# A change to a kernel

A Trainium2 kernel in raw Bass. Each change is traced through the code before it is run; then its result is given, and at the end why.

## The inputs

From the reference program:

~~~python
kernel_name = 'mk_adj_preln_d2_adj_r2_510ff8'
_drawn_inputs = setup_inputs
def setup_inputs(seed: int=0):
    np.random.seed(seed)
    _w = jnp.asarray
    def _rec_inputs():
        import jax
        import jax.numpy as jnp
        _gk = jax.random.key(seed)
        x = -0.000929 + 1 * jax.random.normal(jax.random.fold_in(_gk, 1), (4096, 128), jnp.float32)
        _a = jax.random.bernoulli(jax.random.fold_in(_gk, 2), 0.00390625, (4096, 4096))
        _a = jnp.logical_or(_a, jnp.eye(4096, dtype=bool))
        _af = _a.astype(jnp.float32)
        _af = _af * jax.random.uniform(jax.random.fold_in(_gk, 3), (4096, 4096), jnp.float32, 0.05, 1)
        adj = _af
        return (x, adj)
    x, adj = _rec_inputs()
    def _L0_gnn_setup():
        import jax, jax.numpy as jnp
        import numpy as np
        N = 4096
        H = 128
        key = jax.random.key(seed)
        k_x, k_A, k_W = jax.random.split(key, 3)
        x = jax.random.normal(k_x, (N, H), dtype=jnp.float32)
        A = jax.random.uniform(k_A, (N, N), dtype=jnp.float32)
        alpha = jnp.array([0.5], dtype=jnp.float32)
        bound = 1.0 / np.sqrt(H)
        W = jax.random.uniform(k_W, (H, H), dtype=jnp.float32, minval=-bound, maxval=bound)
        b = jnp.zeros((H,), dtype=jnp.float32)
        t = jnp.zeros((1,), dtype=jnp.float32)
        return {'t': t, 'x': x, 'A': A, 'alpha': alpha, 'W': W, 'b': b}
    _L0_gnn_all = _L0_gnn_setup()
    _L0_gnn_in = {k: v for k, v in _L0_gnn_all.items() if k in ('t', 'alpha', 'W', 'b')}
    del _L0_gnn_all
    def _L1_gnn_setup():
        import jax, jax.numpy as jnp
        import numpy as np
        def _lap_mul(A, x):
            d = 1.0 / jnp.sqrt(jnp.sum(A, axis=-1))
            return d[:, None] * (A @ (d[:, None] * x))
        key = jax.random.key(seed)
        k1, k2, k3, k4, k5, k6 = jax.random.split(key, 6)
        N, D_IN, D_OUT = (2048, 128, 128)
        x = jax.random.normal(k1, (N, D_IN), dtype=jnp.float32)
        A = jax.random.uniform(k2, (N, N), dtype=jnp.float32)
        s1 = 1.0 / np.sqrt(D_IN)
        W1 = jax.random.uniform(k3, (D_IN, D_OUT), minval=-s1, maxval=s1, dtype=jnp.float32)
        b1 = jax.random.uniform(k4, (D_OUT,), minval=-s1, maxval=s1, dtype=jnp.float32)
        W2 = jax.random.uniform(k5, (D_IN, D_OUT), minval=-s1, maxval=s1, dtype=jnp.float32)
        b2 = jax.random.uniform(k6, (D_OUT,), minval=-s1, maxval=s1, dtype=jnp.float32)
        return {'x': x, 'A': A, 'W1': W1, 'b1': b1, 'W2': W2, 'b2': b2, 'sigma': 1, 'k': 4}
    _L1_gnn_all = _L1_gnn_setup()
    _L1_gnn_in = {k: v for k, v in _L1_gnn_all.items() if k in ('W1', 'b1', 'W2', 'b2')}
    del _L1_gnn_all
    return {'x': x, 'adj': adj, 'L0_gnn_t': _L0_gnn_in['t'], 'L0_gnn_alpha': _L0_gnn_in['alpha'], 'L0_gnn_W': _L0_gnn_in['W'], 'L0_gnn_b': _L0_gnn_in['b'], 'L1_gnn_W1': _L1_gnn_in['W1'], 'L1_gnn_b1': _L1_gnn_in['b1'], 'L1_gnn_W2': _L1_gnn_in['W2'], 'L1_gnn_b2': _L1_gnn_in['b2']}
def setup_inputs(seed=0):
    import zlib
    import numpy as np
    out = dict(_drawn_inputs(seed))
    spreads = {'L0_gnn_b': (0.0, 0.1)}
    factors = {'L1_gnn_b1': 2.767}
    for name, (base, spread) in spreads.items():
        noise = np.random.default_rng([zlib.crc32(name.encode()), seed]).standard_normal(out[name].shape)
        drawn = base * np.exp(spread * noise) if base else spread * noise
        out[name] = jnp.asarray(drawn.astype(out[name].dtype))
    for name, factor in factors.items():
        out[name] = (out[name] * factor).astype(out[name].dtype)
    return out
~~~

## The kernel

This version passes the check below. Parts that the changes do not touch are left out, as marked.

~~~python
from contextlib import ExitStack
import concourse.bass as bass
from concourse import mybir
F32 = mybir.dt.float32
F32R = mybir.dt.float32r
U32 = mybir.dt.uint32
ALU = mybir.AluOpType
ACT = mybir.ActivationFunctionType
AX = mybir.AxisListType
P = 128
CHUNK = 512
K = CHUNK // P
SLOTS = 4
NEAR = 4
TOP = 8
LN_EPS = 1e-5
SIM_EPS = 1e-10
LEAK = 0.1
DMA = 16
def graph_layers(nc, x_d, at_d, alpha_d, wt_d, b_d, w1_d, b1_d, w2_d, b2_d, ident_d, out_d, u_d):
    N, H = x_d.shape
    TILES = N // P
    CHUNKS = N // CHUNK
    GROUPS = TILES // K
    LAPS = GROUPS // SLOTS
    SWEEP = CHUNKS * GROUPS
    PAIRS = CHUNKS // 2
# ... lines 28 to 31 left out
    with ExitStack() as ctx:
        def sb(name, shape, dt=F32):
            return ctx.enter_context(nc.sbuf_tensor(name, shape, dt))
        def sem(name):
            return ctx.enter_context(nc.semaphore(name))
        x_sb = sb("x_sb", [P, TILES, P])
        h1 = sb("h1", [P, TILES, P])
        ring = sb("ring", [P, SLOTS, K, CHUNK])
        ident = sb("ident", [P, P])
        ones = sb("ones", [P, P])
        zeros = sb("zeros", [P, CHUNK])
# ... lines 43 to 58 left out
        d2_col = sb("d2_col", [P, TILES])
        sq_col = sb("sq_col", [P, TILES])
        sim = sb("sim", [P, TILES, NEAR])
        near = sb("near", [P, TILES, NEAR], U32)
# ... lines 63 to 74 left out
        feat_now = sb("feat_now", [P, K, P])
        z_hi_now = sb("z_hi_now", [P, K, P], F32R)
        z_lo_now = sb("z_lo_now", [P, K, P], F32R)
        pick = sb("pick", [P, P], F32R)
# ... lines 79 to 81 left out
        dist = sb("dist", [P, K, NEAR])
        sim_sum = sb("sim_sum", [P, K])
        sim_deg = sb("sim_deg", [P, K])
        idx_now = sb("idx_now", [P, 2, K * NEAR], U32)
        KB = 1024
        arena = sb("arena", [P, 112 * KB // 4])
        arena_at = nc.sbuf_base - 112 * KB
        def region(name, offset, shape, dt=F32):
            return nc.alloc_sbuf_tensor_at(name, shape, dt, offset=arena_at + offset * KB)
        h_t = region("h_t", 32, [P, N])
        acc = region("acc", 48, [P, K, CHUNK])
        feat_a = region("feat_a", 64, [P, TILES, P])
        feat_b = [region(f"feat_b_{x}", o, [P, TILES, P], F32R) for x, o in (("hi", 0), ("lo", 16))]
        a_parts2 = [region(f"a2_{x}", o, [P, 2, K, CHUNK], F32R) for x, o in (("hi", 80), ("lo", 96))]
        z_hi = region("z_hi", 32, [P, N], F32R)
        z_lo = region("z_lo", 48, [P, N], F32R)
        z_norm = region("z_norm", 64, [P, N], F32R)
        rows = region("rows", 0, [P, 2, N])
        feat_c = [region(f"feat_c_{x}", o, [P, TILES, P], F32R) for x, o in (("hi", 80), ("lo", 96))]
        a_parts3 = [region(f"a3_{x}", o, [P, 2, K, CHUNK], F32R) for x, o in (("hi", 0), ("lo", 16))]
        gathered = region("gathered", 32, [P, 2, K * NEAR, P])
        y_all = region("y_all", 48, [P, N])
        near_sum = region("near_sum", 64, [P, K, P])
        out_sb = region("out_sb", 68, [P, 2, K, P])
        psum = ctx.enter_context(nc.psum_tensor("psum", [P, 8, CHUNK], F32))
        BANK_W, BANK_DEG, BANK_T, BANK_Q = 2, 3, 4, 5
        BANK_PAIRS = 4
        ps_w = psum[:, BANK_W, :].rearrange("p (k f) -> p k f", k=K)
# ... lines 110 to 113 left out
        small_in = [sem(f"small_in{i}") for i in range(8)]
        load_done = [sem(f"load_done{s}") for s in range(SLOTS)]
        pe_groups = sem("pe_groups")
        dve_groups = sem("dve_groups")
        hi_ready = sem("hi_ready")
        tile_in = [sem(f"tile_in{k}") for k in range(K)]
        tile_used = sem("tile_used")
        unread = sem("unread")
        consts = sem("consts")
# ... lines 123 to 130 left out
        y_kept = sem("y_kept")
        near_psum = sem("near_psum")
        y3_ready = sem("y3_ready")
        w_ready = sem("w_ready")
        w_used = sem("w_used")
# ... lines 136 to 142 left out
        zt_psum = sem("zt_psum")
        zt_split = sem("zt_split")
        z_done = sem("z_done")
        q_psum = sem("q_psum")
        q_split = sem("q_split")
        q_done = sem("q_done")
        z_staged = sem("z_staged")
        pair_ready = sem("pair_ready")
        pair_free = sem("pair_free")
# ... lines 152 to 157 left out
        feat_ready = sem("feat_ready")
        feat_c_ready = sem("feat_c_ready")
        u_stored = sem("u_stored")
        idx_ready = sem("idx_ready")
        rows_in = [[sem(f"rows_in{s}_{k}") for k in range(K)] for s in range(2)]
        rows_scaled = sem("rows_scaled")
        near_ready = sem("near_ready")
        b2_added = sem("b2_added")
        stored = [sem(f"stored{s}") for s in range(2)]
        def free_at_first(eng, *whats):
            for what in whats:
                eng.sem_inc(what, 1)
        EARLY = 2
        NEAR_AT = 4
        at_tiles = at_d.rearrange("c g p (k n) -> g k p c n", k=K)
        def tiles(t, c):
            return t[:, bass.ds(c * K, K)] if not isinstance(c, int) else t[:, c * K:(c + 1) * K]
        def tile_at(t, i):
            return t[:, bass.ds(i, 1)] if not isinstance(i, int) else t[:, i:i + 1]
        def cols(t, c):
            return t[:, bass.ds(c * CHUNK, CHUNK)] if not isinstance(c, int) else t[:, c * CHUNK:(c + 1) * CHUNK]
        def over_features(v):
# ... lines 180 to 182 left out
        def wait_apart(eng, what, value):
            eng.wait_ge(what, value)
            eng.sem_inc(unread, 1)
        def tiles_of(d, c):
            return tiles(d, c)
        def early_tile(k):
            return ring[:, SLOTS // 2 + k // 2, (k % 2) * EARLY:(k % 2 + 1) * EARLY, :]
        def arrived(eng, sweep, c, g):
            before = sweep * CHUNKS * LAPS - (EARLY * LAPS if sweep == 2 else 0)
            eng.wait_ge(load_done[g % SLOTS], (c * LAPS + (g // SLOTS + 1 + before)) * DMA)
        def split_count(sweep, c, g):
            return c * GROUPS + (g + 1 + ((sweep - 1) * SWEEP - (EARLY * GROUPS if sweep == 2 else 0)))
        block = ctx.enter_context(nc.Block())
        @block.sync
        def _(sp):
            for g in range(GROUPS):
                sp.dma_start(x_sb[:, g * K:(g + 1) * K, :], x_tiles[:, g * K:(g + 1) * K, :]).then_inc(x_in, DMA)
            def load(sweep, c, g):
                n = c * GROUPS + g + (sweep * SWEEP - (EARLY * GROUPS if sweep == 2 else 0))
                if sweep == 0 and (not isinstance(n, int) or n >= SLOTS):
                    sp.wait_ge(pe_groups, n - SLOTS + 1)
                if sweep == 1 and isinstance(n, int) and n - SLOTS < SWEEP:
                    sp.wait_ge(pe_groups, n - SLOTS + 1)
                if not isinstance(n, int) or n >= SLOTS:
                    sp.wait_ge(dve_groups, n - SLOTS + 1)
                sp.dma_start(ring[:, g % SLOTS].rearrange("p k n -> p (k n)"),
                             at_d[c, g]).then_inc(load_done[g % SLOTS], DMA)
            for sweep in range(2):
                for g in range(GROUPS):
                    load(sweep, 0, g)
                with sp.Fori(1, CHUNKS) as c:
                    for g in range(GROUPS):
                        load(sweep, c, g)
            def load_tiles(i, first):
                for k in range(K):
                    if not first:
                        sp.wait_ge(tile_used, i * K + k + 1 - K)
                    sp.dma_start(early_tile(k), at_tiles[i, k][:, 0:EARLY, :]).then_inc(tile_in[k], DMA)
            sp.wait_ge(dve_groups, 2 * SWEEP)
            load_tiles(0, True)
            with sp.Fori(1, GROUPS) as i:
                load_tiles(i, False)
            for g in range(GROUPS):
                if g % SLOTS == SLOTS // 2 and g < SLOTS:
                    sp.wait_ge(tile_used, TILES)
                load(2, EARLY, g)
            with sp.Fori(EARLY + 1, CHUNKS) as c:
                for g in range(GROUPS):
                    load(2, c, g)
        @block.tensor
        def _(pe):
            def transposes(g):
# ... lines 235 to 239 left out
                last.then_inc(ht_psum, 1)
            def stream(sweep, c, par, feat, between):
                first = isinstance(c, int) and c == 0
                for g in range(GROUPS):
                    if sweep == 0 and first:
                        transposes(g)
                    arrived(pe, sweep, c, g)
                    for k in range(K):
                        t = g * K + k
                        last = nc.tensor.matmul(psum[:, par, :], feat[:, t, :], ring[:, g % SLOTS, k, :],
                                                start=(t == 0), stop=(t == TILES - 1))
                    last.then_inc(pe_groups, 1)
                    if between is not None:
                        between(g)
            def stream_parts(sweep, c, par, feat, a_parts, between):
                for g in range(GROUPS):
                    if sweep == 1 and isinstance(c, int) and c == 0:
                        pe.wait_ge(feat_b_ready, g + 2)
                    if sweep == 2 and g == 0:
                        pe.wait_ge(y_kept, c - 1)
                    if sweep == 2 and isinstance(c, int) and c == EARLY:
                        pe.wait_ge(feat_c_ready, g + 1)
                    pe.wait_ge(hi_ready, split_count(sweep, c, g))
                    for k in range(K):
                        for m in range(2):
                            nc.tensor.matmul(psum[:, par, :], feat[m][:, g * K + k, :], a_parts[0][:, g % 2, k, :],
                                             start=(g == k == m == 0), stop=False)
                    pe.wait_ge(dve_groups, split_count(sweep, c, g) + SWEEP)
                    for k in range(K):
                        last = nc.tensor.matmul(psum[:, par, :], feat[0][:, g * K + k, :], a_parts[1][:, g % 2, k, :],
                                                start=False, stop=(g == GROUPS - 1 and k == K - 1))
                    last.then_inc(pe_groups, 1)
                    if between is not None:
                        between(g)
            def weights(n, rhs):
                pe.wait_ge(w_used, n + 1)
                for k in range(K):
                    last = nc.tensor.matmul(ps_w[:, k, :], prod_t[:, k * P:(k + 1) * P], rhs[:, :], start=True, stop=True)
                return last
            def finish1(c, g):
                if g == 1:
                    pe.wait_ge(y1_ready, c + 1)
                    weights(c, wt)
                    for k in range(K):
                        last = nc.tensor.matmul(ps_deg[:, k:k + 1], deg_part[:, k * P:(k + 1) * P], ones[:, 0:1], start=True, stop=True)
                    last.then_inc(w_ready, 1)
            def finish2(c, g):
                if g == 0:
                    pe.wait_ge(y_ready, c + 1)
                    weights(c + CHUNKS, w1).then_inc(w_ready, 1)
                if g == 3:
                    pe.wait_ge(z_ready, c + 1)
                    pe.wait_ge(z_done, c + 1)
                    for k in range(K):
                        last = nc.tensor.transpose(ps_t[:, k * P:(k + 1) * P], norm[:, k, :], ident[:, :])
                    last.then_inc(zt_psum, 1)
                if g == 5:
                    pe.wait_ge(zt_split, c + 1)
                    pe.wait_ge(q_done, c + 1)
                    nc.tensor.matmul(ps_q, ones[:, :], z_sq_t[:, :], start=True, stop=True).then_inc(q_psum, 1)
            def turn_near(c):
                pe.wait_ge(near_ready, c + 1)
                pe.wait_ge(y3_ready, c + 1)
                for k in range(K):
                    last = nc.tensor.transpose(ps_t[:, k * P:(k + 1) * P], near_sum[:, k, :], ident[:, :])
                last.then_inc(near_psum, 1)
            def weigh3(c):
                pe.wait_ge(y3_ready, c + 2)
                weights(c + 2 * CHUNKS, w2).then_inc(w_ready, 1)
            def finish3(c, g, near_at):
                if g == 2:
                    weigh3(c - 3)
                if g == near_at:
                    turn_near(c - 2)
            def first3(g):
                if g == 0:
                    turn_near(0)
                finish3(3, g, GROUPS - 1)
            free_at_first(pe, zt_psum, q_psum, near_psum)
            def run_sweep(stream, before, finish):
                stream(0, 0, before)
                with pe.Fori(0, CHUNKS // 2 - 1) as i:
                    for j in range(1, 3):
                        stream(i * 2 + j, j % 2, lambda g, c=i * 2 + j: finish(c, g))
                stream(CHUNKS - 1, 1, lambda g: finish(CHUNKS - 1, g))
            for i in range(1, 8):
                pe.wait_ge(small_in[i], DMA)
            pe.wait_ge(consts, 1)
            run_sweep(lambda c, par, b: stream(0, c, par, feat_a, b), None, lambda c, g: finish1(c - 1, g))
            run_sweep(lambda c, par, b: stream_parts(1, c, par, feat_b, a_parts2, b),
                      lambda g: finish1(CHUNKS - 1, g), lambda c, g: finish2(c - 1, g))
            for g in range(GROUPS):
                finish2(CHUNKS - 1, g)
            pe.wait_ge(z_done, CHUNKS + 1)
            pe.wait_ge(q_done, CHUNKS + 1)
            pe.wait_ge(w_used, 2 * CHUNKS + 1)
            for b in range(EARLY):
                nc.tensor.matmul(psum[:, b, :], zeros[:, 0:P], zeros[:, :], start=True, stop=False, skip_group_check=True)
            def early(i, k):
                pe.wait_ge(feat_ready, i + 1)
                pe.wait_ge(tile_in[k], (i + 1) * DMA)
                for b in range(EARLY):
                    last = nc.tensor.matmul(psum[:, b, :], feat_now[:, k, :], early_tile(k)[:, b, :],
                                            start=False, stop=False, skip_group_check=True)
                last.then_inc(tile_used, 1)
            def distances(i, lag):
                for k in range(K):
                    pe.wait_ge(z_staged, i * K + (k + 1))
                    for q in range(PAIRS):
                        pe.wait_ge(pair_free, (i * K + k) * PAIRS + (q + 1))
                        parts = ((pick[:, :], z_norm), (z_hi_now[:, k, :], z_hi), (z_hi_now[:, k, :], z_lo),
                                 (z_lo_now[:, k, :], z_hi))
                        for m, (lhs, rhs) in enumerate(parts):
                            for b in range(2):
                                last = nc.tensor.matmul(psum[:, BANK_PAIRS + 2 * (q % 2) + b, :], lhs, cols(rhs, 2 * q + b),
                                                        start=(m == 0), stop=(m == len(parts) - 1))
                        last.then_inc(pair_ready, 1)
                    if lag:
                        early(i - 2, k)
            for i in range(2):
                distances(i, False)
            with pe.Fori(2, GROUPS) as i:
                distances(i, True)
            for i in range(GROUPS - 2, GROUPS):
                for k in range(K):
                    early(i, k)
            pe.wait_ge(pair_free, TILES * PAIRS + 2)
            pe.wait_ge(y_kept, EARLY)
            stream_parts(2, EARLY, 0, feat_c, a_parts3, None)
            stream_parts(2, EARLY + 1, 1, feat_c, a_parts3, first3)
            with pe.Fori(EARLY // 2 + 1, CHUNKS // 2) as i:
                for par in range(2):
                    stream_parts(2, i * 2 + par, par, feat_c, a_parts3, lambda g, c=i * 2 + par: finish3(c, g, NEAR_AT + 1))
            weigh3(CHUNKS - 3)
            for c in range(CHUNKS - 2, CHUNKS):
                turn_near(c)
                weigh3(c)
        @block.scalar
        def _(act):
            for i, (to, of) in enumerate(((alpha, alpha_d), (ident, ident_d), (wt, wt_d), (w1, w1_d), (w2, w2_d),
                                          (b_row, b_d), (b1_row, b1_d), (b2_row, b2_d))):
                act.dma_start(to[:, :], of).then_inc(small_in[i], DMA)
            free_at_first(act, h1_ready, sq_ready)
            for par in range(2):
                act.sem_inc(stored[par], DMA)
            def h_of(g):
                act.wait_ge(h_norm, g + 1)
                nc.scalar.activation(feat_a[:, g * K:(g + 1) * K, :], h1[:, g * K:(g + 1) * K, :], ACT.Relu).then_inc(h_ready, 1)
            def ht_of(g):
                act.wait_ge(ht_psum, g + 1)
                nc.scalar.activation(cols(h_t, g), psum[:, BANK_T + g % 2, :], ACT.Copy, scale=beta[:, 0:1]).then_inc(ht_ready, 1)
            for g in range(GROUPS):
                h_of(g)
# ... lines 393 to 395 left out
            def features(c):
# ... lines 397 to 402 left out
                act.drain()
                nc.scalar.activation(tiles(feat_b[0], c), feat_now[:, :, :], ACT.Copy).then_inc(h1_ready, 1)
            with act.Fori(0, CHUNKS - 1) as c:
                features(c)
            def upper(sweep, c, g, a_parts):
                act.wait_ge(pe_groups, split_count(sweep, c, g) + (SWEEP - 2))
                arrived(act, sweep, c, g)
                nc.scalar.activation(a_parts[0][:, g % 2], ring[:, g % SLOTS], ACT.Copy).then_inc(hi_ready, 1)
# ... lines 411 to 450 left out
            def rows_of(i, before):
                for k in range(K):
                    act.wait_ge(row_free, i * K + (k + 1))
                    for half_row in range(2):
                        for q in range(half_row * PAIRS // 2, (half_row + 1) * PAIRS // 2):
                            wait_apart(act, pair_ready, (i * K + k) * PAIRS + (q + 1))
                            nc.scalar.activation(rows[:, k % 2, q * 2 * CHUNK:(q + 1) * 2 * CHUNK],
                                                 psum[:, BANK_PAIRS + 2 * (q % 2):BANK_PAIRS + 2 * (q % 2) + 2, :].rearrange("p b n -> p (b n)"),
                                                 ACT.Relu, scale=-2.0, bias=tile_at(sq_col, i * K + k)).then_inc(pair_free, 1)
                        act.drain()
                        part = rows[:, k % 2, half_row * N // 2:(half_row + 1) * N // 2]
# ... lines 462 to 468 left out
            similarities(GROUPS - 1, True)
            def keep(c, par):
                nc.scalar.activation(cols(y_all, c), psum[:, par, :], ACT.Copy).then_inc(y_kept, 1)
            def store_out(c, slot):
                act.wait_ge(w_used, c + (2 * CHUNKS + 2))
                act.dma_start(tiles_of(out_tiles, c), out_sb[:, slot]).then_inc(stored[slot], DMA)
            def scale_rows(c, par, uses, k):
                wait_apart(act, rows_in[par][k], uses * (NEAR * DMA) + NEAR * DMA)
                for j in range(NEAR):
                    row = gathered[:, par, k * NEAR + j, :]
                    last = nc.scalar.activation(row, row, ACT.Copy, scale=tile_at(sim, c * K + k)[:, 0, j:j + 1])
                last.then_inc(rows_scaled, 1)
            def chunk3(c, par, uses, before, store, slot, near_at):
                for g in range(GROUPS):
                    upper(2, c, g, a_parts3)
                    if g == 1 and before is not None:
                        act.wait_ge(pe_groups, split_count(2, c, g) + (SWEEP - 2))
                        keep(c - 1, before)
                    for k in range(K):
                        if g == min(near_at - 3 + k, near_at - 1):
                            scale_rows(c - EARLY, par, uses, k)
                    if g == GROUPS - 1 and store is not None:
                        store_out(store, slot)
            act.wait_ge(tile_used, TILES)
            act.wait_ge(row_free, TILES + 2)
            for b in range(EARLY):
                keep(b, b)
            chunk3(EARLY, 0, 0, None, None, None, GROUPS)
            chunk3(EARLY + 1, 1, 0, 0, 0, 0, GROUPS - 2)
            with act.Fori(EARLY // 2 + 1, CHUNKS // 2) as i:
                chunk3(i * 2, 0, i - 1, 1, i * 2 - 3, 1, NEAR_AT)
                chunk3(i * 2 + 1, 1, i - 1, 0, i * 2 - 2, 0, NEAR_AT)
            for k in range(K):
                scale_rows(CHUNKS - 2, 0, CHUNKS // 2 - 1, k)
            act.wait_ge(pe_groups, split_count(2, CHUNKS - 1, GROUPS - 1) + SWEEP)
            keep(CHUNKS - 1, 1)
            store_out(CHUNKS - 3, 1)
            for k in range(K):
                scale_rows(CHUNKS - 1, 1, CHUNKS // 2 - 1, k)
            for c in range(CHUNKS - 2, CHUNKS):
                store_out(c, c % 2)
            for slot in range(2):
                act.wait_ge(stored[slot], (CHUNKS // 2 + 1) * DMA)
        @block.vector
        def _(dve):
            free_at_first(dve, w_used, z_done, q_done, y3_ready, feat_b_ready)
            dve.wait_ge(x_in, GROUPS * DMA)
            for t in range(TILES):
                nc.vector.bn_stats(stats[:, t, :], x_sb[:, t, :])
# ... lines 518 to 520 left out
            dve.drain()
            nc.vector.tensor_scalar(var_eps[:, :], mean_var[:, :, 1], LN_EPS, None, ALU.add).then_inc(var_ready, 1)
            dve.wait_ge(small_in[0], DMA)
            nc.vector.tensor_scalar(beta[:, :], alpha[:, :], -1.0, 1.0, ALU.mult, ALU.add)
            dve.wait_ge(rstd_ready, 1)
# ... lines 526 to 608 left out
            def lower(sweep, c, g, a_parts):
                dve.wait_ge(hi_ready, split_count(sweep, c, g))
                nc.vector.tensor_tensor(a_parts[1][:, g % 2], ring[:, g % SLOTS], a_parts[0][:, g % 2].bitcast(F32),
                                        ALU.subtract).then_inc(dve_groups, 1)
# ... lines 613 to 651 left out
            dve.sem_inc(row_free, 2)
            def search(i, before):
                dve.drain()
                for k in range(K):
                    wait_apart(dve, row_ready, i * K + (k + 1))
                    nc.vector.max(top8[:, k, :], rows[:, k % 2, :])
                    dve.drain()
                    nc.vector.max_index(idx8[:, k, :], top8[:, k, :], rows[:, k % 2, :]).then_inc(row_free, 1)
                    if k == 2 and before:
                        degrees(i - 1)
                dve.drain()
                nc.vector.tensor_copy(tiles(near, i), idx8[:, :, 0:NEAR])
                nc.vector.tensor_scalar(dist_in[:, :, :], top8[:, :, 0:NEAR], -1.0, SIM_EPS, ALU.mult, ALU.add).then_inc(dist_wanted, 1)
            def degrees(i):
                dve.wait_ge(sim_ready, i + 1)
                nc.vector.tensor_reduce(sim_sum[:, :], tiles(sim, i), AX.X, ALU.add)
                dve.drain()
                nc.vector.tensor_tensor(sim_deg[:, :], sim_sum[:, :], tiles(deg, i), ALU.add).then_inc(deg2_wanted, 1)
            search(0, False)
            with dve.Fori(1, GROUPS) as i:
                search(i, True)
            degrees(GROUPS - 1)
            def lay_indices(c, par):
                nc.vector.tensor_copy(idx_now[:, par, :].rearrange("p (k j) -> p k j", k=K), tiles(near, c)).then_inc(idx_ready, 1)
            def near_sums(c, par):
                dve.wait_ge(rows_scaled, c * K + K)
                dve.wait_ge(near_psum, c + 1)
                rows_at = gathered[:, par].rearrange("p (k j) f -> p k j f", k=K)
                nc.vector.tensor_tensor(rows_at[:, :, 0:2], rows_at[:, :, 0:2], rows_at[:, :, 2:4], ALU.add)
                dve.drain()
                nc.vector.tensor_tensor(near_sum[:, :, :], rows_at[:, :, 0], rows_at[:, :, 1], ALU.add).then_inc(near_ready, 1)
            def product(c):
                dve.wait_ge(y_kept, c + 1)
                dve.wait_ge(w_ready, c + 2 * CHUNKS)
                dve.wait_ge(near_psum, c + 2)
                nc.vector.tensor_tensor(prod_t[:, :], ps_t, cols(y_all, c), ALU.add).then_inc(y3_ready, 1)
            def outputs(c, par, uses):
                dve.wait_ge(w_ready, c + (2 * CHUNKS + 1))
                dve.wait_ge(stored[par], uses * DMA)
                for k in range(K):
                    last = nc.vector.scalar_tensor_tensor(out=out_sb[:, par, k, :], in0=ps_w[:, k, :], scalar=tile_at(d2_col, c * K + k),
                                                          in1=tile_at(x_sb, c * K + k)[:, 0, :], op0=ALU.mult, op1=ALU.add)
                last.then_inc(w_used, 1)
            def chunk3(c, par, out_uses, near_at):
                for g in range(GROUPS):
                    lower(2, c, g, a_parts3)
                    if g == 1 and out_uses is not None:
                        product(c - 3)
                    if g == 5 and out_uses is not None:
                        outputs(c - 3, 1 - par, out_uses)
                    if g == near_at:
                        near_sums(c - EARLY, par)
                        dve.drain()
                        lay_indices(c, par)
            dve.wait_ge(b2_added, GROUPS)
            dve.drain()
            for par in range(2):
                lay_indices(par, par)
            chunk3(EARLY, 0, None, GROUPS - 1)
            chunk3(EARLY + 1, 1, 1, GROUPS - 2)
            with dve.Fori(EARLY // 2 + 1, CHUNKS // 2) as i:
                chunk3(i * 2, 0, i - 1, NEAR_AT)
                chunk3(i * 2 + 1, 1, i, NEAR_AT)
            near_sums(CHUNKS - 2, 0)
            product(CHUNKS - 3)
            outputs(CHUNKS - 3, 1, CHUNKS // 2 - 1)
            product(CHUNKS - 2)
            outputs(CHUNKS - 2, 0, CHUNKS // 2)
            near_sums(CHUNKS - 1, 1)
            product(CHUNKS - 1)
            outputs(CHUNKS - 1, 1, CHUNKS // 2)
        @block.gpsimd
        def _(pool):
            nc.gpsimd.memset(neg_half[:, :], -0.5)
# ... lines 726 to 732 left out
            pool.drain()
            nc.gpsimd.memset(ones[:, :], 1.0).then_inc(consts, 1)
            pool.wait_ge(var_ready, 1)
            nc.gpsimd.tensor_tensor(rstd0[:, :], var_eps[:, :], neg_half[:, :], ALU.pow).then_inc(rstd_ready, 1)
            with pool.Fori(0, CHUNKS) as c:
                pool.wait_ge(pow_wanted, c + 1)
                nc.gpsimd.tensor_tensor(pow_out[:, :, :], pow_in[:, :, :],
                                        neg_half[:, 0:2 * K].rearrange("p (a k) -> p a k", a=2), ALU.pow).then_inc(pow_ready, 1)
# ... lines 741 to 744 left out
            def roots(i):
                pool.wait_ge(dist_wanted, i + 1)
                nc.gpsimd.tensor_tensor(dist[:, :, :], dist_in[:, :, :], half[:, :, :], ALU.pow).then_inc(dist_ready, 1)
            def scaled(i, first):
                pool.wait_ge(deg2_wanted, i + 1)
                nc.gpsimd.tensor_tensor(tiles(d2_col, i), sim_deg[:, :], neg_half[:, 0:K], ALU.pow)
                pool.drain()
                if not first:
                    pool.wait_ge(tile_used, i * K)
                    pool.wait_ge(u_stored, i * DMA)
                nc.gpsimd.tensor_tensor(feat_now[:, :, :], tiles(h1, i), over_features(tiles(d2_col, i)),
                                        ALU.mult).then_inc(feat_ready, 1)
                pool.drain()
                pool.dma_start(tiles_of(u_tiles, i), feat_now[:, :, :]).then_inc(u_stored, DMA)
                nc.gpsimd.tensor_copy(tiles(feat_c[0], i), feat_now[:, :, :])
                pool.drain()
                nc.gpsimd.tensor_tensor(tiles(feat_c[1], i), feat_now[:, :, :], tiles(feat_c[0], i).bitcast(F32),
                                        ALU.subtract).then_inc(feat_c_ready, 1)
            def add_b2(i):
                nc.gpsimd.tensor_tensor(tiles(x_sb, i), tiles(x_sb, i), over_tiles(b2_row[:, :]), ALU.add).then_inc(b2_added, 1)
            def step(i, before):
                add_b2(i)
                for k in range(K):
                    pool.wait_ge(pair_ready, (i * K + k + 1) * PAIRS)
                    stage(i + 1, k)
                if before:
                    scaled(i - 1, before == "first")
                roots(i)
            pool.wait_ge(small_in[7], DMA)
            pool.wait_ge(z_done, CHUNKS + 1)
            for k in range(K):
                stage(0, k)
# ... lines 777 to 782 left out
            roots(GROUPS - 1)
            scaled(GROUPS - 1, False)
            pool.wait_ge(u_stored, GROUPS * DMA)
            with pool.Fori(0, CHUNKS // 2) as i:
                for par in range(2):
                    wait_apart(pool, idx_ready, i * 2 + (par + 1))
                    for m in range(K * NEAR):
                        nc.gpsimd.indirect_dma_start(
                            out=gathered[:, par, m, :], out_offset=None, in_=u_d,
                            in_offset=bass.IndirectOffsetOnAxis(ap=idx_now[:, par, m:m + 1], axis=0)).then_inc(rows_in[par][m // NEAR], DMA)
def kernel(x, adj, L0_gnn_t, L0_gnn_alpha, L0_gnn_W, L0_gnn_b, L1_gnn_W1, L1_gnn_b1, L1_gnn_W2, L1_gnn_b2):
    import numpy as np
    import concourse.bacc as bacc
# ... lines 796 to 811 left out
    ins = [nc.dram_tensor(f"in_{k}", a.shape, mybir.dt.from_np(a.dtype), kind="ExternalInput").ap() for k, a in arrays.items()]
    out = nc.dram_tensor("out", (n, h), F32, kind="ExternalOutput").ap()
    scratch = nc.dram_tensor("scaled_features", (n, h), F32, kind="Internal").ap()
# ... lines 815 to 818 left out
~~~

## The check

Each version is built for the chip and then run in the instruction-level simulator with its race detector on. The run must end, and the outputs must be finite and agree with the reference within bounds. A version can fail by a data race, a semaphore race, a deadlock, NaN or inf, wrong values, a read of memory that it has not written, or a refusal by the build. The simulator fills memory that was never written with NaN and refuses most reads of bytes that still belong to an earlier tile. The race detector takes semaphore waits and drains, with what follows from them, as order. Queue order serves between TensorE's matmuls and transposes, except in the row-tile case below; on another engine it does not order a compute instruction's write after an earlier compute instruction's read, whatever the distance. It also counts as data races, when nothing orders them, two engines on one PSUM bank and 32-partition quadrant, reads included; two matmuls from different row tiles of one tiling mode into one bank and quadrant; and two Pool instructions in which different Q7 cores both read or both write the same 16 partitions, the cores being counted from each operand's start partition. A wait on an engine's compute instruction covers its earlier compute instructions. Most reads of SBUF or PSUM bytes last written under another tensor's name are refused, padding included.

## Change 1, to the kernel above

~~~diff
--- before.py
+++ after.py
@@ -12,6 +12,7 @@
 K = CHUNK // P
 SLOTS = 4
 NEAR = 4
+ROW_SLOTS = 3
 TOP = 8
 LN_EPS = 1e-5
 SIM_EPS = 1e-10
@@ -82,7 +83,7 @@
         dist = sb("dist", [P, K, NEAR])
         sim_sum = sb("sim_sum", [P, K])
         sim_deg = sb("sim_deg", [P, K])
-        idx_now = sb("idx_now", [P, 2, K * NEAR], U32)
+        idx_now = sb("idx_now", [P, ROW_SLOTS, K * NEAR], U32)
         KB = 1024
         arena = sb("arena", [P, 112 * KB // 4])
         arena_at = nc.sbuf_base - 112 * KB
@@ -99,10 +100,10 @@
         rows = region("rows", 0, [P, 2, N])
         feat_c = [region(f"feat_c_{x}", o, [P, TILES, P], F32R) for x, o in (("hi", 80), ("lo", 96))]
         a_parts3 = [region(f"a3_{x}", o, [P, 2, K, CHUNK], F32R) for x, o in (("hi", 0), ("lo", 16))]
-        gathered = region("gathered", 32, [P, 2, K * NEAR, P])
+        gathered = [region(f"gathered{s}", o, [P, K * NEAR, P]) for s, o in enumerate((32, 40, 72))]
         y_all = region("y_all", 48, [P, N])
         near_sum = region("near_sum", 64, [P, K, P])
-        out_sb = region("out_sb", 68, [P, 2, K, P])
+        out_sb = region("out_sb", 66, [P, ROW_SLOTS, K, P])
         psum = ctx.enter_context(nc.psum_tensor("psum", [P, 8, CHUNK], F32))
         BANK_W, BANK_DEG, BANK_T, BANK_Q = 2, 3, 4, 5
         BANK_PAIRS = 4
@@ -158,17 +159,15 @@
         feat_ready = sem("feat_ready")
         feat_c_ready = sem("feat_c_ready")
         u_stored = sem("u_stored")
-        idx_ready = sem("idx_ready")
-        rows_in = [[sem(f"rows_in{s}_{k}") for k in range(K)] for s in range(2)]
+        rows_in = [[sem(f"rows_in{s}_{k}") for k in range(K)] for s in range(ROW_SLOTS)]
         rows_scaled = sem("rows_scaled")
         near_ready = sem("near_ready")
         b2_added = sem("b2_added")
-        stored = [sem(f"stored{s}") for s in range(2)]
+        stored = [sem(f"stored{s}") for s in range(ROW_SLOTS)]
         def free_at_first(eng, *whats):
             for what in whats:
                 eng.sem_inc(what, 1)
-        EARLY = 2
-        NEAR_AT = 4
+        EARLY = 3
         at_tiles = at_d.rearrange("c g p (k n) -> g k p c n", k=K)
         def tiles(t, c):
             return t[:, bass.ds(c * K, K)] if not isinstance(c, int) else t[:, c * K:(c + 1) * K]
@@ -186,7 +185,7 @@
         def tiles_of(d, c):
             return tiles(d, c)
         def early_tile(k):
-            return ring[:, SLOTS // 2 + k // 2, (k % 2) * EARLY:(k % 2 + 1) * EARLY, :]
+            return ring[:, SLOTS // 2 + k % 2, 0:EARLY, :]
         def arrived(eng, sweep, c, g):
             before = sweep * CHUNKS * LAPS - (EARLY * LAPS if sweep == 2 else 0)
             eng.wait_ge(load_done[g % SLOTS], (c * LAPS + (g // SLOTS + 1 + before)) * DMA)
@@ -215,8 +214,8 @@
                         load(sweep, c, g)
             def load_tiles(i, first):
                 for k in range(K):
-                    if not first:
-                        sp.wait_ge(tile_used, i * K + k + 1 - K)
+                    if not first or k >= 2:
+                        sp.wait_ge(tile_used, i * K + k - 1)
                     sp.dma_start(early_tile(k), at_tiles[i, k][:, 0:EARLY, :]).then_inc(tile_in[k], DMA)
             sp.wait_ge(dve_groups, 2 * SWEEP)
             load_tiles(0, True)
@@ -298,7 +297,7 @@
                     pe.wait_ge(q_done, c + 1)
                     nc.tensor.matmul(ps_q, ones[:, :], z_sq_t[:, :], start=True, stop=True).then_inc(q_psum, 1)
             def turn_near(c):
-                pe.wait_ge(near_ready, c + 1)
+                pe.wait_ge(near_ready, c + (ROW_SLOTS + 1))
                 pe.wait_ge(y3_ready, c + 1)
                 for k in range(K):
                     last = nc.tensor.transpose(ps_t[:, k * P:(k + 1) * P], near_sum[:, k, :], ident[:, :])
@@ -306,82 +305,36 @@
             def weigh3(c):
                 pe.wait_ge(y3_ready, c + 2)
                 weights(c + 2 * CHUNKS, w2).then_inc(w_ready, 1)
-            def finish3(c, g, near_at):
+            def even3(i, g):
+                if g == 1:
+                    weigh3(i * 3 - 6)
+                if g == 4:
+                    turn_near(i * 3 - 5)
+                if g == 6:
+                    weigh3(i * 3 - 5)
+            def odd3(i, g):
+                if g == 0:
+                    turn_near(i * 3 - 4)
                 if g == 2:
-                    weigh3(c - 3)
-                if g == near_at:
-                    turn_near(c - 2)
-            def first3(g):
-                if g == 0:
-                    turn_near(0)
-                finish3(3, g, GROUPS - 1)
-            free_at_first(pe, zt_psum, q_psum, near_psum)
-            def run_sweep(stream, before, finish):
-                stream(0, 0, before)
-                with pe.Fori(0, CHUNKS // 2 - 1) as i:
-                    for j in range(1, 3):
-                        stream(i * 2 + j, j % 2, lambda g, c=i * 2 + j: finish(c, g))
-                stream(CHUNKS - 1, 1, lambda g: finish(CHUNKS - 1, g))
-            for i in range(1, 8):
-                pe.wait_ge(small_in[i], DMA)
-            pe.wait_ge(consts, 1)
-            run_sweep(lambda c, par, b: stream(0, c, par, feat_a, b), None, lambda c, g: finish1(c - 1, g))
-            run_sweep(lambda c, par, b: stream_parts(1, c, par, feat_b, a_parts2, b),
-                      lambda g: finish1(CHUNKS - 1, g), lambda c, g: finish2(c - 1, g))
-            for g in range(GROUPS):
-                finish2(CHUNKS - 1, g)
-            pe.wait_ge(z_done, CHUNKS + 1)
-            pe.wait_ge(q_done, CHUNKS + 1)
-            pe.wait_ge(w_used, 2 * CHUNKS + 1)
-            for b in range(EARLY):
-                nc.tensor.matmul(psum[:, b, :], zeros[:, 0:P], zeros[:, :], start=True, stop=False, skip_group_check=True)
-            def early(i, k):
-                pe.wait_ge(feat_ready, i + 1)
-                pe.wait_ge(tile_in[k], (i + 1) * DMA)
-                for b in range(EARLY):
-                    last = nc.tensor.matmul(psum[:, b, :], feat_now[:, k, :], early_tile(k)[:, b, :],
-                                            start=False, stop=False, skip_group_check=True)
-                last.then_inc(tile_used, 1)
-            def distances(i, lag):
-                for k in range(K):
-                    pe.wait_ge(z_staged, i * K + (k + 1))
-                    for q in range(PAIRS):
-                        pe.wait_ge(pair_free, (i * K + k) * PAIRS + (q + 1))
-                        parts = ((pick[:, :], z_norm), (z_hi_now[:, k, :], z_hi), (z_hi_now[:, k, :], z_lo),
-                                 (z_lo_now[:, k, :], z_hi))
-                        for m, (lhs, rhs) in enumerate(parts):
-                            for b in range(2):
-                                last = nc.tensor.matmul(psum[:, BANK_PAIRS + 2 * (q % 2) + b, :], lhs, cols(rhs, 2 * q + b),
-                                                        start=(m == 0), stop=(m == len(parts) - 1))
-                        last.then_inc(pair_ready, 1)
-                    if lag:
-                        early(i - 2, k)
-            for i in range(2):
-                distances(i, False)
-            with pe.Fori(2, GROUPS) as i:
-                distances(i, True)
-            for i in range(GROUPS - 2, GROUPS):
-                for k in range(K):
-                    early(i, k)
-            pe.wait_ge(pair_free, TILES * PAIRS + 2)
-            pe.wait_ge(y_kept, EARLY)
-            stream_parts(2, EARLY, 0, feat_c, a_parts3, None)
-            stream_parts(2, EARLY + 1, 1, feat_c, a_parts3, first3)
-            with pe.Fori(EARLY // 2 + 1, CHUNKS // 2) as i:
-                for par in range(2):
-                    stream_parts(2, i * 2 + par, par, feat_c, a_parts3, lambda g, c=i * 2 + par: finish3(c, g, NEAR_AT + 1))
-            weigh3(CHUNKS - 3)
-            for c in range(CHUNKS - 2, CHUNKS):
-                turn_near(c)
-                weigh3(c)
+                    weigh3(i * 3 - 4)
+                if g == 6:
+                    turn_near(i * 3 - 3)
+            stream_parts(2, EARLY, 1, feat_c, a_parts3, None)
+            turn_near(0)
+            with pe.Fori(2, CHUNKS // 2) as i:
+                stream_parts(2, i * 2, 0, feat_c, a_parts3, lambda g: even3(i, g))
+                stream_parts(2, i * 2 + 1, 1, feat_c, a_parts3, lambda g: odd3(i, g))
+            weigh3(CHUNKS - 2)
+            turn_near(CHUNKS - 1)
+            weigh3(CHUNKS - 1)
         @block.scalar
         def _(act):
             for i, (to, of) in enumerate(((alpha, alpha_d), (ident, ident_d), (wt, wt_d), (w1, w1_d), (w2, w2_d),
                                           (b_row, b_d), (b1_row, b1_d), (b2_row, b2_d))):
                 act.dma_start(to[:, :], of).then_inc(small_in[i], DMA)
             free_at_first(act, h1_ready, sq_ready)
-            for par in range(2):
-                act.sem_inc(stored[par], DMA)
+            for slot in range(ROW_SLOTS):
+                act.sem_inc(stored[slot], DMA)
             def h_of(g):
                 act.wait_ge(h_norm, g + 1)
                 nc.scalar.activation(feat_a[:, g * K:(g + 1) * K, :], h1[:, g * K:(g + 1) * K, :], ACT.Relu).then_inc(h_ready, 1)
@@ -472,43 +425,54 @@
             def store_out(c, slot):
                 act.wait_ge(w_used, c + (2 * CHUNKS + 2))
                 act.dma_start(tiles_of(out_tiles, c), out_sb[:, slot]).then_inc(stored[slot], DMA)
-            def scale_rows(c, par, uses, k):
-                wait_apart(act, rows_in[par][k], uses * (NEAR * DMA) + NEAR * DMA)
+            def scale_rows(c, slot, uses, k):
+                if isinstance(uses, int):
+                    act.wait_ge(rows_in[slot][k], (uses + 1) * NEAR * DMA)
+                else:
+                    wait_apart(act, rows_in[slot][k], (uses + 1) * (NEAR * DMA))
                 for j in range(NEAR):
-                    row = gathered[:, par, k * NEAR + j, :]
+                    row = gathered[slot][:, k * NEAR + j, :]
                     last = nc.scalar.activation(row, row, ACT.Copy, scale=tile_at(sim, c * K + k)[:, 0, j:j + 1])
                 last.then_inc(rows_scaled, 1)
-            def chunk3(c, par, uses, before, store, slot, near_at):
-                for g in range(GROUPS):
-                    upper(2, c, g, a_parts3)
-                    if g == 1 and before is not None:
-                        act.wait_ge(pe_groups, split_count(2, c, g) + (SWEEP - 2))
-                        keep(c - 1, before)
-                    for k in range(K):
-                        if g == min(near_at - 3 + k, near_at - 1):
-                            scale_rows(c - EARLY, par, uses, k)
-                    if g == GROUPS - 1 and store is not None:
-                        store_out(store, slot)
+            def scale_rows_with(g, at, c, slot, uses):
+                for k in range(K):
+                    if g == min(at - 2 + k, at):
+                        scale_rows(c, slot, uses, k)
             act.wait_ge(tile_used, TILES)
             act.wait_ge(row_free, TILES + 2)
             for b in range(EARLY):
                 keep(b, b)
-            chunk3(EARLY, 0, 0, None, None, None, GROUPS)
-            chunk3(EARLY + 1, 1, 0, 0, 0, 0, GROUPS - 2)
-            with act.Fori(EARLY // 2 + 1, CHUNKS // 2) as i:
-                chunk3(i * 2, 0, i - 1, 1, i * 2 - 3, 1, NEAR_AT)
-                chunk3(i * 2 + 1, 1, i - 1, 0, i * 2 - 2, 0, NEAR_AT)
-            for k in range(K):
-                scale_rows(CHUNKS - 2, 0, CHUNKS // 2 - 1, k)
+            for g in range(GROUPS):
+                upper(2, EARLY, g, a_parts3)
+                scale_rows_with(g, GROUPS - 1, 0, 0, 0)
+            def keep_with(g, c, par):
+                if g == 1:
+                    act.wait_ge(pe_groups, split_count(2, c, GROUPS - 1) + SWEEP)
+                    keep(c, par)
+            with act.Fori(2, CHUNKS // 2) as i:
+                for g in range(GROUPS):
+                    upper(2, i * 2, g, a_parts3)
+                    keep_with(g, i * 2 - 1, 1)
+                    scale_rows_with(g, 2, i * 3 - 5, 1, i - 2)
+                    scale_rows_with(g, 6, i * 3 - 4, 2, i - 2)
+                    if g == 4:
+                        store_out(i * 3 - 6, 0)
+                for g in range(GROUPS):
+                    upper(2, i * 2 + 1, g, a_parts3)
+                    keep_with(g, i * 2, 0)
+                    scale_rows_with(g, 4, i * 3 - 3, 0, i - 1)
+                    if g == 1:
+                        store_out(i * 3 - 5, 1)
+                    if g == 5:
+                        store_out(i * 3 - 4, 2)
             act.wait_ge(pe_groups, split_count(2, CHUNKS - 1, GROUPS - 1) + SWEEP)
             keep(CHUNKS - 1, 1)
-            store_out(CHUNKS - 3, 1)
+            store_out(CHUNKS - 2, 0)
             for k in range(K):
-                scale_rows(CHUNKS - 1, 1, CHUNKS // 2 - 1, k)
-            for c in range(CHUNKS - 2, CHUNKS):
-                store_out(c, c % 2)
-            for slot in range(2):
-                act.wait_ge(stored[slot], (CHUNKS // 2 + 1) * DMA)
+                scale_rows(CHUNKS - 1, 1, (CHUNKS - 1) // ROW_SLOTS, k)
+            store_out(CHUNKS - 1, 1)
+            for slot in range(ROW_SLOTS):
+                act.wait_ge(stored[slot], (len(range(slot, CHUNKS, ROW_SLOTS)) + 1) * DMA)
         @block.vector
         def _(dve):
             free_at_first(dve, w_used, z_done, q_done, y3_ready, feat_b_ready)
@@ -671,12 +635,10 @@
             with dve.Fori(1, GROUPS) as i:
                 search(i, True)
             degrees(GROUPS - 1)
-            def lay_indices(c, par):
-                nc.vector.tensor_copy(idx_now[:, par, :].rearrange("p (k j) -> p k j", k=K), tiles(near, c)).then_inc(idx_ready, 1)
-            def near_sums(c, par):
+            def near_sums(c, slot):
                 dve.wait_ge(rows_scaled, c * K + K)
                 dve.wait_ge(near_psum, c + 1)
-                rows_at = gathered[:, par].rearrange("p (k j) f -> p k j f", k=K)
+                rows_at = gathered[slot][:, :, :].rearrange("p (k j) f -> p k j f", k=K)
                 nc.vector.tensor_tensor(rows_at[:, :, 0:2], rows_at[:, :, 0:2], rows_at[:, :, 2:4], ALU.add)
                 dve.drain()
                 nc.vector.tensor_tensor(near_sum[:, :, :], rows_at[:, :, 0], rows_at[:, :, 1], ALU.add).then_inc(near_ready, 1)
@@ -685,41 +647,49 @@
                 dve.wait_ge(w_ready, c + 2 * CHUNKS)
                 dve.wait_ge(near_psum, c + 2)
                 nc.vector.tensor_tensor(prod_t[:, :], ps_t, cols(y_all, c), ALU.add).then_inc(y3_ready, 1)
-            def outputs(c, par, uses):
+            def outputs(c, slot, uses):
                 dve.wait_ge(w_ready, c + (2 * CHUNKS + 1))
-                dve.wait_ge(stored[par], uses * DMA)
-                for k in range(K):
-                    last = nc.vector.scalar_tensor_tensor(out=out_sb[:, par, k, :], in0=ps_w[:, k, :], scalar=tile_at(d2_col, c * K + k),
+                dve.wait_ge(stored[slot], (uses + 1) * DMA)
+                for k in range(K):
+                    last = nc.vector.scalar_tensor_tensor(out=out_sb[:, slot, k, :], in0=ps_w[:, k, :], scalar=tile_at(d2_col, c * K + k),
                                                           in1=tile_at(x_sb, c * K + k)[:, 0, :], op0=ALU.mult, op1=ALU.add)
                 last.then_inc(w_used, 1)
-            def chunk3(c, par, out_uses, near_at):
-                for g in range(GROUPS):
-                    lower(2, c, g, a_parts3)
-                    if g == 1 and out_uses is not None:
-                        product(c - 3)
-                    if g == 5 and out_uses is not None:
-                        outputs(c - 3, 1 - par, out_uses)
-                    if g == near_at:
-                        near_sums(c - EARLY, par)
-                        dve.drain()
-                        lay_indices(c, par)
+            def even3(i, g):
+                if g == 0:
+                    product(i * 3 - 6)
+                if g == 2:
+                    outputs(i * 3 - 6, 0, i - 2)
+                if g == 3:
+                    near_sums(i * 3 - 5, 1)
+                if g == 5:
+                    product(i * 3 - 5)
+                if g == 7:
+                    outputs(i * 3 - 5, 1, i - 2)
+                    near_sums(i * 3 - 4, 2)
+            def odd3(i, g):
+                if g == 1:
+                    product(i * 3 - 4)
+                if g == 3:
+                    outputs(i * 3 - 4, 2, i - 2)
+                if g == 5:
+                    near_sums(i * 3 - 3, 0)
             dve.wait_ge(b2_added, GROUPS)
-            dve.drain()
-            for par in range(2):
-                lay_indices(par, par)
-            chunk3(EARLY, 0, None, GROUPS - 1)
-            chunk3(EARLY + 1, 1, 1, GROUPS - 2)
-            with dve.Fori(EARLY // 2 + 1, CHUNKS // 2) as i:
-                chunk3(i * 2, 0, i - 1, NEAR_AT)
-                chunk3(i * 2 + 1, 1, i, NEAR_AT)
-            near_sums(CHUNKS - 2, 0)
-            product(CHUNKS - 3)
-            outputs(CHUNKS - 3, 1, CHUNKS // 2 - 1)
+            dve.sem_inc(near_ready, ROW_SLOTS)
+            for g in range(GROUPS):
+                lower(2, EARLY, g, a_parts3)
+            near_sums(0, 0)
+            with dve.Fori(2, CHUNKS // 2) as i:
+                for g in range(GROUPS):
+                    lower(2, i * 2, g, a_parts3)
+                    even3(i, g)
+                for g in range(GROUPS):
+                    lower(2, i * 2 + 1, g, a_parts3)
+                    odd3(i, g)
             product(CHUNKS - 2)
-            outputs(CHUNKS - 2, 0, CHUNKS // 2)
+            outputs(CHUNKS - 2, 0, (CHUNKS - 2) // ROW_SLOTS)
             near_sums(CHUNKS - 1, 1)
             product(CHUNKS - 1)
-            outputs(CHUNKS - 1, 1, CHUNKS // 2)
+            outputs(CHUNKS - 1, 1, (CHUNKS - 1) // ROW_SLOTS)
         @block.gpsimd
         def _(pool):
             nc.gpsimd.memset(neg_half[:, :], -0.5)
@@ -783,13 +753,20 @@
             roots(GROUPS - 1)
             scaled(GROUPS - 1, False)
             pool.wait_ge(u_stored, GROUPS * DMA)
-            with pool.Fori(0, CHUNKS // 2) as i:
-                for par in range(2):
-                    wait_apart(pool, idx_ready, i * 2 + (par + 1))
-                    for m in range(K * NEAR):
-                        nc.gpsimd.indirect_dma_start(
-                            out=gathered[:, par, m, :], out_offset=None, in_=u_d,
-                            in_offset=bass.IndirectOffsetOnAxis(ap=idx_now[:, par, m:m + 1], axis=0)).then_inc(rows_in[par][m // NEAR], DMA)
+            def gather(c, slot):
+                pool.wait_ge(near_ready, c + 1)
+                nc.gpsimd.tensor_copy(idx_now[:, slot, :].rearrange("p (k j) -> p k j", k=K), tiles(near, c))
+                pool.drain()
+                for m in range(K * NEAR):
+                    nc.gpsimd.indirect_dma_start(
+                        out=gathered[slot][:, m, :], out_offset=None, in_=u_d,
+                        in_offset=bass.IndirectOffsetOnAxis(ap=idx_now[:, slot, m:m + 1], axis=0)).then_inc(rows_in[slot][m // NEAR], DMA)
+            whole = CHUNKS // ROW_SLOTS
+            with pool.Fori(0, whole) as i:
+                for slot in range(ROW_SLOTS):
+                    gather(i * ROW_SLOTS + slot, slot)
+            for c in range(whole * ROW_SLOTS, CHUNKS):
+                gather(c, c % ROW_SLOTS)
 def kernel(x, adj, L0_gnn_t, L0_gnn_alpha, L0_gnn_W, L0_gnn_b, L1_gnn_W1, L1_gnn_b1, L1_gnn_W2, L1_gnn_b2):
     import numpy as np
     import concourse.bacc as bacc
~~~

### Trace

Step 1. The diff in order.
- Constants: `ROW_SLOTS = 3` is new.
- `idx_now` grows from 2 to 3 slots, which is 64 bytes more per partition.
- `gathered` becomes three regions at 32, 40 and 72 KB. `out_sb` moves to 66 KB with 3 slots.
- Semaphores: `idx_ready` goes, `rows_in` becomes 3x4, `stored` becomes 3. `EARLY` becomes 3, and `NEAR_AT` goes.
- `early_tile(k)` becomes `ring[:, SLOTS // 2 + k % 2, 0:EARLY, :]`.
- Sync: the `tile_used` wait in `load_tiles` changes.
- Tensor: `turn_near` waits `c + (ROW_SLOTS + 1)`. `finish3` and `first3` go, `even3` and `odd3` arrive, and the same hunk removes everything from `free_at_first(pe, ...)` through `early` and `distances`.
- Scalar: `stored` is seeded for three slots; `scale_rows`, the keeps and the stores are rescheduled.
- Vector: `lay_indices` goes; `near_sums`, `outputs` and the chunk loop change; `near_ready` is seeded with 3.
- Pool: `gather` copies the indices itself and waits on `near_ready`.

Step 2. Sizes. N=4096, so TILES=32, CHUNKS=8, GROUPS=8, LAPS=2, SWEEP=64. Each `gathered[s]` holds 16*128*4 = 8 KB: 32-40, 40-48 and 72-80. `y_all` takes 48-64, `near_sum` 64-66, `out_sb` 3*4*128*4 = 6 KB at 66-72, and `feat_c` 80-112. The regions tile exactly and stay within 112 KB. Semaphores change by -1+4+1 = +4. The printed lists are far below 256.

Step 3. Does `early_tile` still fit its ring slot? A slot is [K=4, CHUNK]; three chunks fit. k=0 and k=2 share slot 2, k=1 and k=3 share slot 3. Load of tile n = 4i+k must follow use of tile n-2, so it needs `tile_used` >= n-1. The line is `sp.wait_ge(tile_used, i * K + k - 1)`: i=0, k=2 gives 1; i=0, k=3 gives 2; i=1, k=0 gives 3. These values are right, provided that something increments `tile_used`.

Step 4. Who increments `tile_used`? The only printed increment was `last.then_inc(tile_used, 1)` inside `early`, on the tensor queue. The large tensor hunk removes `def early(i, k):` and each call of it. The hunk header says 82 lines become 36. The new side counts 3 context lines, 14 for `even3`/`odd3` with the one kept `if g == 2:`, 8 lines of issue, then 6+2+3 in the scalar block, 36 in all. So the removal is real, and the lines do not reappear elsewhere in the diff.

Step 5. What the tensor queue now issues. The definitions of `transposes`, `stream`, `stream_parts`, `weights`, `finish1`, `finish2`, `turn_near`, `weigh3`, `even3` and `odd3` issue nothing by themselves. The first issuing line is `stream_parts(2, EARLY, 1, feat_c, a_parts3, None)`. Gone with the block:
- `free_at_first(pe, zt_psum, q_psum, near_psum)`;
- the waits on `small_in` and `consts`;
- both `run_sweep` calls, hence all of sweeps 0 and 1 with their `pe_groups`, `ht_psum` and `w_ready` increments;
- the waits on `z_done`, `q_done` and `w_used`;
- the opening zero matmuls of the early banks;
- `distances`, the only printed producer of `pair_ready`;
- `early`, and the waits on `pair_free` and `y_kept`.

Step 6. First tensor instruction by hand. c=3, g=0, sweep 2: `pe.wait_ge(y_kept, c - 1)` wants 2. `y_kept` is raised only by `keep` on the scalar queue. The first `keep` follows `act.wait_ge(tile_used, TILES)`, which wants 32. By step 4 nothing raises `tile_used`, so `y_kept` stays 0. The tensor queue stops at its first wait and never increments `pe_groups`.

Step 7. Could an earlier part of the scalar queue supply something that frees it? `ht_of(g)` waits `act.wait_ge(ht_psum, g + 1)`. The printed increment of `ht_psum` is `last.then_inc(ht_psum, 1)` at the end of `transposes`, called only from `stream(0, 0, ...)`, which is no longer called. Lines around the calls of `ht_of` are left out, so the exact first scalar stop is not fixed here. The later wait on `tile_used` is printed and cannot pass in any case.

Step 8. The sync queue. In `load(0, 0, g)` slots 0 to 3 are loaded unwaited. At g=4, n=4, `sp.wait_ge(pe_groups, n - SLOTS + 1)` wants 1. The tensor queue issues its first `last.then_inc(pe_groups, 1)` after the `y_kept` wait, so the value is 0 for ever. Sync stops with four groups loaded. It never reaches `load_tiles`, which itself needs `dve_groups` at 128.

Step 9. Does the tensor queue race or read unwritten bytes before its stop? Its first instruction is preceded by the wait of step 6, so no matmul executes and no PSUM byte is written. The other engines run only the layer-norm prologue: `bn_stats` after `x_in`, the pow on Pool after `var_ready`. These lines lie outside the diff and use none of the rearranged arena regions. The conflict candidates of the new schedule lie beyond waits that cannot be met.

Step 10. Remaining places, briefly. `turn_near(0)` wants `near_ready` 4; DVE seeds 3 and `near_sums(0, 0)` adds one, so the value is consistent. `near_sums(0, 0)` also waits `near_psum` >= 1, whose seed was in the removed `free_at_first`, while its other increment is in `turn_near`. That would be a second closed cycle: `turn_near(0)` needs `near_ready` 4, which needs `near_psum` 1, which needs `turn_near(0)`. `product` likewise expects the seed through `c + 2`.

Step 11. The gathers. `gather(c, slot)` waits `near_ready` >= c+1, so c=0 to 2 pass on the seed of 3, and c=3 needs `near_sums(0, 0)`, which has read slot 0. The Pool copy is followed by `pool.drain()` before the indirect DMAs. For the reuse of `idx_now`, slot 0's DMAs of c=0 completed before `rows_scaled`, hence before `near_ready` 4. These are sound in form.

Step 12. Is a refusal by the build likely ahead of the hang? Removed names `NEAR_AT`, `idx_ready`, `finish3` and `lay_indices` have no printed use left. `free_at_first` is still defined and called by the scalar and vector blocks. The new DVE and Pool operands are SBUF, apart from the unchanged PSUM reads on DVE.

Step 13. Weighing. The tensor queue has lost its first two sweeps, the distances and the early accumulation, while sync, scalar, vector and Pool still wait on their semaphores. The wait on `y_kept` depends on `tile_used`, which no remaining instruction raises, and sync waits on `pe_groups` behind the same stop. This holds on every schedule and comes before any new access. The forecast is that the run never ends. The version still aims at complete output, so it does not read as a probe.

Verdict before the run: it deadlocks (chance of passing: 2 in 100).

### Result

The version deadlocked.

~~~text
DeadlockException: Deadlock detected!
simulate(): machine quiescent with 19 timeline(s) still parked — deadlock:
  core 0 I-2294: parked on SemWait { wait: SyncWait { sync_type: semaphore, id: 109, ant_name: Some("load_done0"), wait_mode: sem_ge_imm, wait_value: Some(32), wait_reg: None }, receive_overhead_ns: 7 }
  core 0 I-3298: parked on SemWait { wait: SyncWait { sync_type: semaphore, id: 136, ant_name: Some("pow_wanted"), wait_mode: sem_ge_reg, wait_value: None, wait_reg: Some("Pool_tmp_3295") }, receive_overhead_ns: 35 }
  core 0 I-409: parked on SemWait { wait: SyncWait { sync_type: semaphore, id: 131, ant_name: Some("y_kept"), wait_mode: sem_ge_imm, wait_value: Some(2), wait_reg: None }, receive_overhead_ns: 12 }
  core 0 I-86: parked on SemWait { wait: SyncWait { sync_type: semaphore, id: 113, ant_name: Some("pe_groups"), wait_mode: sem_ge_imm, wait_value: Some(1), wait_reg: None }, receive_overhead_ns: 0 }
  core 0 I-933: parked on SemWait { wait: SyncWait { sync_type: semaphore, id: 127, ant_name: Some("ht_psum"), wait_mode: sem_ge_imm, wait_value: Some(1), wait_reg: None }, receive_overhead_ns: 8 }
[cut]
~~~

## Trying a fix

Steps 5 to 8 found it: the tensor hunk deleted the issuing code. `y_kept` at 2 is the tensor queue's first wait, `pe_groups` at 1 is sync's, and `ht_psum` at 1 fits step 7. The repair restores that code ahead of `stream_parts(2, EARLY, 1, ...)`, step 10's seed included.

~~~diff
--- before.py
+++ after.py
@@ -320,4 +320,54 @@
                 if g == 6:
                     turn_near(i * 3 - 3)
+            free_at_first(pe, zt_psum, q_psum, near_psum)
+            def run_sweep(stream, before, finish):
+                stream(0, 0, before)
+                with pe.Fori(0, CHUNKS // 2 - 1) as i:
+                    for j in range(1, 3):
+                        stream(i * 2 + j, j % 2, lambda g, c=i * 2 + j: finish(c, g))
+                stream(CHUNKS - 1, 1, lambda g: finish(CHUNKS - 1, g))
+            for i in range(1, 8):
+                pe.wait_ge(small_in[i], DMA)
+            pe.wait_ge(consts, 1)
+            run_sweep(lambda c, par, b: stream(0, c, par, feat_a, b), None, lambda c, g: finish1(c - 1, g))
+            run_sweep(lambda c, par, b: stream_parts(1, c, par, feat_b, a_parts2, b),
+                      lambda g: finish1(CHUNKS - 1, g), lambda c, g: finish2(c - 1, g))
+            for g in range(GROUPS):
+                finish2(CHUNKS - 1, g)
+            pe.wait_ge(z_done, CHUNKS + 1)
+            pe.wait_ge(q_done, CHUNKS + 1)
+            pe.wait_ge(w_used, 2 * CHUNKS + 1)
+            for b in range(EARLY):
+                nc.tensor.matmul(psum[:, b, :], zeros[:, 0:P], zeros[:, :], start=True, stop=False, skip_group_check=True)
+            def early(i, k):
+                pe.wait_ge(feat_ready, i + 1)
+                pe.wait_ge(tile_in[k], (i + 1) * DMA)
+                for b in range(EARLY):
+                    last = nc.tensor.matmul(psum[:, b, :], feat_now[:, k, :], early_tile(k)[:, b, :],
+                                            start=False, stop=False, skip_group_check=True)
+                last.then_inc(tile_used, 1)
+            def distances(i, lag):
+                for k in range(K):
+                    pe.wait_ge(z_staged, i * K + (k + 1))
+                    for q in range(PAIRS):
+                        pe.wait_ge(pair_free, (i * K + k) * PAIRS + (q + 1))
+                        parts = ((pick[:, :], z_norm), (z_hi_now[:, k, :], z_hi), (z_hi_now[:, k, :], z_lo),
+                                 (z_lo_now[:, k, :], z_hi))
+                        for m, (lhs, rhs) in enumerate(parts):
+                            for b in range(2):
+                                last = nc.tensor.matmul(psum[:, BANK_PAIRS + 2 * (q % 2) + b, :], lhs, cols(rhs, 2 * q + b),
+                                                        start=(m == 0), stop=(m == len(parts) - 1))
+                        last.then_inc(pair_ready, 1)
+                    if lag:
+                        early(i - 2, k)
+            for i in range(2):
+                distances(i, False)
+            with pe.Fori(2, GROUPS) as i:
+                distances(i, True)
+            for i in range(GROUPS - 2, GROUPS):
+                for k in range(K):
+                    early(i, k)
+            pe.wait_ge(pair_free, TILES * PAIRS + 2)
+            pe.wait_ge(y_kept, EARLY)
             stream_parts(2, EARLY, 1, feat_c, a_parts3, None)
             turn_near(0)
~~~

The restored block again supplies `pe_groups`, `ht_psum`, `pair_ready`, `tile_used` and the seeds. With `EARLY` at 3 it also accumulates in bank 2, which is `BANK_W`; the wait on `w_used` before the zero matmuls and the one on `y_kept` after them separate the two uses. The counts of the three-slot schedule close for all eight chunks. The remaining risk is a race in the new schedule, which the deadlock hid. Chance of passing: 85 in 100.

The patched version passed the check.

The run confirms that the restored producers end the deadlock and that the three-slot schedule then finishes without a race and within bounds; the patched version was not run on a chip. It cures the fault and gives up no part of the change. No run tested a restored line alone. `pe.wait_ge(y_kept, EARLY)` adds nothing: the first `hi_ready` of `stream_parts(2, EARLY, 1, ...)` follows all three early `keep` calls.

## Why change 1 failed

The rule is in the code: a `wait_ge` passes only when instructions that can still run raise its semaphore far enough. Before the change the tensor block itself issued the sweeps, the distances and the early products, and so fed every queue that waits on them; the change deleted those lines. A chip would hang as well, since the Trainium skill's page on debugging hangs names unsatisfiable semaphore waits as a cause; not run.

The trace in hindsight. The forecast was right. Steps 4 to 6 decided it, and step 8 holds. Step 4's count of 36 lines is also right. Step 7 left the first scalar stop open because lines are left out; I-933 is likely the wait of `ht_of(0)`. Step 9's "The other engines run only the layer-norm prologue" is too narrow: I-2294 waits for slot 0's second load, which belongs to the adjacency stream, so an engine had gone past the layer norm; the forecast does not rest on it. Step 10's second cycle follows from the code, but no run tested it. Steps 10 and 11 also judged the `near_ready` counts and the gathers sound, and the patched version ran through them without a fault.

To carry over. When a change removes code from an engine's block, list every call and increment that it removes. Then find, for each semaphore still waited on, remaining producers that can run before the wait passes and that raise it far enough.
